# A change to a kernel

A Trainium2 kernel in raw Bass. Each change is traced through the code before it is run; then its result is given, and at the end why.

## The inputs

The reference program's inputs, by name, type and shape:

~~~text
x: float32 [4, 512, 512]
ctx_512: float32 [4, 512, 128]
mask_SxS2_bk1: bool [512, 512]
mask_BxS2_bf0: bool [4, 512]
g_xattn: float32 [1]
g_ffn: float32 [1]
L0_xattn_Wq: float32 [128, 128]
L0_xattn_bq: float32 [128]
L0_xattn_Wk: float32 [128, 128]
L0_xattn_bk: float32 [128]
L0_ffn_Wg: float32 [8, 512]
L0_ffn_W1: float32 [8, 256, 512]
L0_ffn_W2: float32 [8, 512, 256]
L0_ffn_W3: float32 [8, 256, 512]
L0_ffn_bias: float32 [8]
~~~

## The kernel

This version passes the check below. Parts that the changes do not touch are left out, as marked.

~~~python
from contextlib import ExitStack
import concourse.bass as bass
from concourse import mybir
F32 = mybir.dt.float32
F32R = mybir.dt.float32r
BF16 = mybir.dt.bfloat16
U8 = mybir.dt.uint8
I32 = mybir.dt.int32
U32 = mybir.dt.uint32
ALU = mybir.AluOpType
ACT = mybir.ActivationFunctionType
AX_X = mybir.AxisListType.X
ds = bass.ds
P = 128
EPS = 1e-5
MASKED = -1e30
LOWEST = -1e29
SCRATCH = 2048
SPARE = 2 * P
def flamingo_routed_block(nc, x, ctx_t, wqk_t, bqk, gains_bias, attn_mask, key_mask, wg_t, w13, w2, out):
    B, S, D = x.shape
    E = w13.shape[1]
    KC = D // P
    NT = S // P
    TOK = B * S
    TILES = TOK // P
    FC = w2.shape[2] // D
    F = FC * P
    W13 = KC * 2 * F
    W2 = FC * D
    REGION = TOK
    LIST = 2 * TILES + E - 1
    XR = 6
    XG = 3
    GROUPS = (7, 4, 5)
    START = (0, 7, 11)
    END = (7, 11, 16)
    MOST = max(GROUPS)
    SEGMENTS = (7, 8, LIST - 15)
    FIRST = (0, 7, 15, LIST)
    READY = (7, 11, TILES)
    UNITS = 3 * E
    PIECE = W13 // 2
    SPLITS = (1, 1, 2, 2, 1, 2, 1, 2, 1, 1, 1, 2, 1, 1, 2, 1)
    LO_BY_POOL = (0, 1, 2, 4, 6, 7, 9, 10)
    LOADS = {0: (2,), 1: (3,), 2: (4,), 4: (5,), 5: (6,), 6: (7,), 7: (8,), 8: (9, 10, 11), 9: (12,), 10: (13,), 11: (14,),
             12: (15,)}
    SCATTERS = {9: (0, 0, 3), 10: (0, 3, 6), 11: (0, 6, 10), 12: (0, 10, 14)}
    LATE_SCATTERS = {0: (1, 6, 8), 4: (2, 0, 2), 5: (2, 2, 3), 6: (2, 3, 5), 7: (2, 5, 6), 8: (2, 6, 8), 9: (2, 8, 9),
                     10: (2, 9, 10)}
    SPINS = 5
    SLOT_SEMS = 16
    ROWS = (E - 1) * REGION + LIST * P
    RPP = ROWS // P
    assert (B, S, D, E, FC) == (4, 512, 512, 8, 2) and ROWS % P == 0
    with ExitStack() as ctx:
        def sb(name, shape, dt=F32):
            return ctx.enter_context(nc.sbuf_tensor(name, shape, dt))
        def psum(name):
            return ctx.enter_context(nc.psum_tensor(name, [P, 512], F32))
        def sem(name):
            return ctx.enter_context(nc.semaphore(name))
        ctx.enter_context(nc.allow_low_precision(reason="sums of small whole numbers"))
        xn_rows = nc.dram_tensor("xn_rows", [TOK + SPARE, D], F32)
        table = nc.dram_tensor("slot_table", [ROWS, 2], I32)
        w13_hi = sb("w13_hi", [P, E * W13], F32R)
        w13_lo = sb("w13_lo", [P, E * W13], F32R)
        w2_hi = sb("w2_hi", [P, E * W2], F32R)
        w2_lo = sb("w2_lo", [P, E * W2], F32R)
        rows = sb("rows", [P, 2 * XG, D])
        xg = rows[:, 0:XG]
        y = rows[:, XG:XG + 2]
        gate = rows[:, XG + 2].rearrange("p (r s) -> p r s", r=2)
        xt_hi = sb("xt_hi", [P, 2, KC, P], F32R)
        xt_lo = sb("xt_lo", [P, 2, KC, P], F32R)
        gt_hi = sb("gt_hi", [P, F], F32R)
        gt_lo = sb("gt_lo", [P, F], F32R)
        slot = sb("slot", [P, LIST, 2], I32)
        first_phase = w2_hi[:].bitcast(F32)
        def early(first, n):
            return first_phase[:, first * D:(first + n) * D]
        zero_rows = early(0, 1)
        attn_u8 = early(1, 1).bitcast(U8).rearrange("p (t s) -> p t s", t=NT)
        slot_number = early(2, 1)[:, 0:RPP].bitcast(I32)
        key_u8 = early(2, 1)[0:B, 2 * P:2 * P + S // 4].bitcast(U8)
        table_start = early(3, 1)[:, 0:2 * RPP].bitcast(I32).rearrange("p (i c) -> p i c", c=2)
        ctx_sb = early(6, 1)
        q_sb = early(7, 1)
# ... lines 89 to 98 left out
        earlier = sb("earlier", [P, P], BF16)
        ones = sb("ones", [P, P], BF16)
        before = sb("before", [P, E, E], BF16)
        minus_half = sb("minus_half", [P, NT])
        choice = sb("choice", [P, 2, E], I32)
        region_start = sb("region_start", [P, E], I32)
        tile_edge = sb("tile_edge", [P, TILES + 1], I32)
        position = sb("position", [P, LIST], I32)
        ones_row = sb("ones_row", [P, E])
        bn1 = sb("bn1", [P, NT, 6])
# ... lines 109 to 115 left out
        rgain = sb("rgain", [P, NT])
        sum2 = sb("sum2", [P, NT])
        nmean2 = sb("nmean2", [P, NT])
        sqsum2 = sb("sqsum2", [P, NT])
        tg = sb("tg", [P, 2])
        half_gain = sb("half_gain", [P, 1])
        sig = sb("sig", [P, MOST, E])
        sc = sb("sc", [P, MOST, E])
        compared = sb("compared", [P, 2, MOST, E, E], BF16)
        rank = sb("rank", [P, MOST, E])
        chosen = sb("chosen", [P, TILES, E], BF16)
        chosen_sum = sb("chosen_sum", [P, E], BF16)
        wsum = sb("wsum", [P, MOST])
        wrec = sb("wrec", [P, MOST])
        wts = sb("wts", [P, MOST, E])
        slots_all = sc
        is_choice = sb("is_choice", [P, MOST, 2, E])
        parts = sb("parts", [P, MOST, 2, E])
        slot_index = sb("slot_index", [P, 2, MOST, 2], U32)
        entry = sb("entry", [P, TILES, 2, 2], I32)
        used = sb("used", [P, len(SEGMENTS), E])
        compared_f32 = compared[:].rearrange("p c t e f -> p (c t e f)").bitcast(F32)
        full_tiles = compared_f32[:, 0:E * TILES].rearrange("p (e t) -> p e t", e=E)
        passed = compared_f32[:, 0:SEGMENTS[-1] * (E - 1)].rearrange("p (i e) -> p i e", e=E - 1)
        small = [compared_f32[:, 200 + 8 * n:208 + 8 * n] for n in range(5)]
        n_tiles, unused, tiles_up_to, taken = small[0:4]
        row_step = small[4][:, 0:E - 1]
        first_row = compared_f32[:, 240:240 + SEGMENTS[-1]]
        row_sum = compared_f32[:, 280:280 + SEGMENTS[-1]]
        list_expert = sb("list_expert", [P, LIST], I32)
        list_row = sb("list_row", [P, LIST], I32)
        list_landed = sb("list_landed", [P, LIST], I32)
        landed_base = sb("landed_base", [P, LIST + 1], I32)
        bank = [psum(f"bank{i}") for i in range(8)]
        ps_s = bank[0:2]
        ps_neg, ps_t, ps_early, ps_q, ps_k, ps_l = bank[2:]
        ps_pos = (ps_early[:, 0:(MOST + 1) * E], ps_neg[:, 0:(MOST + 1) * E], ps_l[:, 2 * P:2 * P + (MOST + 1) * E])
# ... lines 153 to 168 left out
        s_entry_out = [sem(f"s_entry_out{g}") for g in range(len(GROUPS))]
        s_slot_in = [sem(f"s_slot_in{r}") for r in range(SLOT_SEMS)]
        s_xg_in = [sem(f"s_xg_in{r}") for r in range(XG)]
        s_add = [sem(f"s_add{r}") for r in range(2)]
        s_set = sem("s_set")
        s_const = sem("s_const")
        s_numbers = sem("s_numbers")
        s_ident_bf = sem("s_ident_bf")
        s_table_start = sem("s_table_start")
# ... lines 178 to 207 left out
        s_wt = sem("s_wt")
        s_slots = sem("s_slots")
        s_ls = sem("s_ls")
        s_list = sem("s_list")
        s_xlo = sem("s_xlo")
        s_gate = sem("s_gate")
        s_gated = sem("s_gated")
        s_gt = sem("s_gt")
        s_proj = sem("s_proj")
        s_scores = sem("s_scores")
        s_neg = sem("s_neg")
        s_xpose = sem("s_xpose")
        s_logits = sem("s_logits")
        s_pos = sem("s_pos")
        s_x = sem("s_x")
        s_h = sem("s_h")
        s_g = sem("s_g")
        s_o = sem("s_o")
        RT = 6
        WT = 8
        LS = 14
        CONSTS = 13
        EXPERTS_LISTED = (1, 4, 7)
        ROWS_LISTED = (2, 5, 8)
        LANDED_LISTED = (3, 6, 9)
        def segment(i):
            return sum(i >= first for first in FIRST[1:-1])
        def group_ending(tile):
            return END.index(tile + 1) if tile + 1 in END else None
        def units_in(step):
            done = sum(SPLITS[:step])
            return range(done, done + SPLITS[step])
        def raw(unit):
            first, n = (w13_lo, unit) if unit < 2 * E else (w2_lo, unit - 2 * E)
            return first[:, n * PIECE:(n + 1) * PIECE].bitcast(F32)
        def high(unit):
            first, n = (w13_hi, unit) if unit < 2 * E else (w2_hi, unit - 2 * E)
            return first[:, n * PIECE:(n + 1) * PIECE]
        def low(unit):
            first, n = (w13_lo, unit) if unit < 2 * E else (w2_lo, unit - 2 * E)
            return first[:, n * PIECE:(n + 1) * PIECE]
        def lo_by_dve(unit):
            return unit not in LO_BY_POOL
        def x_row(tile):
            return rows[:, (tile + 2) % XR]
        def normed_row(tile):
            if tile == TILES - 1:
                return x_row(TILES - 3)
            return early(15, 1) if tile % 2 == 0 else early(13, 1)
        def normed_columns(tile):
            row = x_row(TILES - 2) if tile == TILES - 1 else early(12, 1)
            return row.rearrange("p (k s) -> p k s", k=KC)
        block = ctx.enter_context(nc.Block())
        @block.sync
        def _(sp):
            def load_ctx(b):
                if b > 0:
                    sp.wait_ge(s_proj, 2 * b)
                sp.dma_start(ctx_sb[:], ctx_t[b]).then_inc(s_ctx_in, 16)
            def load_x(tile):
                b, t = divmod(tile, NT)
                sp.dma_start(x_row(tile), x[b, t * P:(t + 1) * P, :]).then_inc(s_x_in[tile % XR], 16)
            def store_x1(tile):
                sp.wait_ge(s_x1, tile + 1)
                sp.dma_start(out[SPARE + tile * P:SPARE + (tile + 1) * P, :], x_row(tile)).then_inc(s_x1_out[tile % XR], 16)
            def store_xn(tile):
                sp.wait_ge(s_xn, tile + 1)
                sp.dma_start(xn_rows[SPARE + tile * P:SPARE + (tile + 1) * P, :], normed_row(tile)).then_inc(s_xn_out[tile % 2], 16)
            def reuse_x(tile):
                sp.wait_ge(s_x1_out[tile % XR], 16 * (tile // XR + 1))
                load_x(tile + XR)
            def load_slots(i):
                if i >= SLOT_SEMS:
                    sp.wait_ge(s_slot_in[i % SLOT_SEMS], 16 * (i // SLOT_SEMS))
                if i >= FIRST[2] + 4:
                    sp.wait_ge(s_x, i - 8)
                row = sp.value_load(list_row[0:1, i:i + 1], min_val=0, max_val=ROWS - P)
                sp.dma_start(slot[:, i, :], table[ds(row, P), :]).then_inc(s_slot_in[i % SLOT_SEMS], 16)
            def listed(k):
                sp.wait_ge(s_list, ROWS_LISTED[k])
                for g, n in enumerate(GROUPS):
                    if END[g] <= READY[k]:
                        sp.wait_ge(s_entry_out[g], 16 * 2 * n)
            sp.dma_start(wqk_sb[:], wqk_t).then_inc(s_wqk_in, 16)
            load_ctx(0)
            load_x(0)
            sp.dma_start(bqk_sb[:], bqk).then_inc(s_bqk_in, 16)
            sp.dma_start(key_u8, key_mask).then_inc(s_key_in, 16)
            load_x(1)
            sp.dma_start(gb_sb[:], gains_bias.partition_broadcast(P)).then_inc(s_gains_in, 16)
            for tile in range(2, XR):
                load_x(tile)
            sp.dma_start(wg_sb[:], wg_t).then_inc(s_wg_in, 16)
            load_ctx(1)
            sp.wait_ge(s_set, 1)
            for first in range(0, SPARE, P):
                sp.dma_start(xn_rows[first:first + P, :], zero_rows).then_inc(s_start_out, 16)
                sp.dma_start(out[first:first + P, :], zero_rows).then_inc(s_start_out, 16)
            sp.wait_ge(s_table_start, 2)
            sp.dma_start(table[:].rearrange("(p i) c -> p (i c)", p=P),
                         table_start.rearrange("p i c -> p (i c)")).then_inc(s_start_out, 16)
            for step in range(TILES + 2):
                if 2 <= step:
                    store_xn(step - 2)
                if 2 <= step and step - 2 + XR < TILES:
                    reuse_x(step - 2)
                if step == TILES - 1:
                    listed(0)
                    for i in range(4):
                        load_slots(i)
                if 1 <= step <= TILES:
                    store_x1(step - 1)
                if step % NT == 3 and step // NT + 2 < B:
                    load_ctx(step // NT + 2)
                if step == TILES - 1:
                    for i in range(4, FIRST[1]):
                        load_slots(i)
            for k in (1, 2):
# ... lines 326 to 329 left out
        def _(pool):
            def row_scales(step):
# ... lines 332 to 334 left out
                if last:
                    pool.wait_ge(s_sq, step)
                    pool.tensor_scalar(variances[:, ring, 1:2], sqsum2[:, (step - 1) % NT:(step - 1) % NT + 1], 1.0 / D, EPS,
                                       ALU.mult, ALU.add).then_inc(s_ve2, 1)
                if first:
                    pool.wait_ge(s_mv1, step + 3)
                    pool.tensor_scalar(variances[:, ring, 0:1], mv1[:, ring, 1:2], EPS, float(P), ALU.add,
                                       ALU.mult).then_inc(s_ve1, 1)
                    pool.wait_ge(s_ve1, step + 3)
                if last:
# ... lines 345 to 347 left out
            def row_done(tile):
                pool.wait_ge(s_xn, tile + 1)
                pool.wait_ge(s_x1_out[tile % XR], 16 * (tile // XR + 1))
            def normed(tile):
                col = slice(tile % NT, tile % NT + 1)
                if tile == TILES - 1:
                    row_done(TILES - 3)
                elif tile >= 2:
                    pool.wait_ge(s_xpose, tile - 1)
                    pool.wait_ge(s_xn_out[tile % 2], 16 * (tile // 2))
                pool.wait_ge(s_rstd, tile + 4)
                pool.tensor_scalar(normed_row(tile), x_row(tile), nmean2[:, col], rstds[:, (tile + 3) % NT, 1:2],
                                   ALU.add, ALU.mult).then_inc(s_xn, 1)
            def split_lo(unit):
                pool.wait_ge(s_hi, unit + 1)
                pool.tensor_tensor(low(unit), raw(unit), high(unit).bitcast(F32), ALU.subtract).then_inc(s_lo_pool, 1)
            def enter_slots(g, first, last):
                pool.wait_ge(s_slots, 2 * g + 2)
                if g == 0:
                    pool.wait_ge(s_start_out, 80)
                for t, c in ((n // 2, n % 2) for n in range(first, last)):
                    pool.indirect_dma_start(
                        out=table[:, :], out_offset=bass.IndirectOffsetOnAxis(ap=slot_index[:, g % 2, t, c:c + 1], axis=0),
                        in_=entry[:, START[g] + t, c, :], in_offset=None).then_inc(s_entry_out[g], 16)
            def gather(i):
                if i in FIRST:
                    for r in range(2):
                        pool.wait_ge(s_xn_out[r], 16 * len(range(r, READY[segment(i)], 2)))
                pool.wait_ge(s_slot_in[i % SLOT_SEMS], 16 * (i // SLOT_SEMS + 1))
                if i >= XG:
                    pool.wait_ge(s_x, i - XG + 1)
                else:
                    row_done(TILES - XR + i)
                pool.indirect_dma_start(
                    out=xg[:, i % XG, :], out_offset=None, in_=xn_rows[0:SPARE + P * READY[segment(i)], :],
                    in_offset=bass.IndirectOffsetOnAxis(ap=slot[:, i, 0:1].bitcast(U32), axis=0),
                ).then_inc(s_xg_in[i % XG], 16)
            def add_rows(i):
# ... lines 386 to 388 left out
                if i >= 3:
                    pool.wait_ge(s_list, LANDED_LISTED[segment(i)])
                    landed = pool.value_load(list_landed[0:1, i:i + 1], min_val=16, max_val=16 * LIST)
                pool.wait_ge(s_y, i + 1)
                if i >= 2:
                    pool.wait_ge(s_add[i % 2], 16 * (i // 2))
                if i >= 3:
                    pool.wait_ge(s_add[(i - 1) % 2], landed)
                elif i > 0:
                    pool.wait_ge(s_add[(i - 1) % 2], 16)
                pool.indirect_dma_start(
                    out=out[0:SPARE + P * READY[segment(i)], :],
                    out_offset=bass.IndirectOffsetOnAxis(ap=slot[:, i, 0:1].bitcast(U32), axis=0),
                    in_=y[:, i % 2, :], in_offset=None, compute_op=ALU.add).then_inc(s_add[i % 2], 16)
            pool.memset(zero_rows, 0.0).then_inc(s_set, 1)
            pool.memset(ident[:], 0.0).then_inc(s_set, 1)
            pool.memset(earlier[:], 1.0).then_inc(s_set, 1)
            pool.memset(before[:], 1.0).then_inc(s_set, 1)
            pool.iota(slot_number, pattern=[[1, RPP]], base=0, channel_multiplier=RPP).then_inc(s_numbers, 1)
            pool.memset(table_start[:, :, 1], 0).then_inc(s_table_start, 1)
            pool.wait_ge(s_set, 4)
            pool.affine_select(out=ident[:], in_=ident[:], compare_op=ALU.not_equal, fill=1.0, base=0,
                               pattern=[[-1, P]], channel_multiplier=1).then_inc(s_const, 1)
            pool.memset(minus_half[:], -0.5).then_inc(s_const, 1)
            pool.affine_select(out=earlier[:], in_=earlier[:], compare_op=ALU.is_gt, fill=0.0, base=0,
                               pattern=[[1, P]], channel_multiplier=-1).then_inc(s_const, 1)
            pool.affine_select(out=before[:], in_=before[:], compare_op=ALU.is_gt, fill=0.0, base=0,
                               pattern=[[1, E], [-1, E]], channel_multiplier=0).then_inc(s_const, 1)
            pool.memset(ones[:], 1.0).then_inc(s_const, 1)
            pool.memset(ones_row[:], 1.0).then_inc(s_const, 1)
            pool.memset(used[:, 0, :], 0.0).then_inc(s_const, 1)
            pool.iota(entry[:], pattern=[[P, TILES], [0, 4]], base=SPARE, channel_multiplier=1).then_inc(s_const, 1)
            pool.iota(choice[:], pattern=[[1, 2], [0, E]], base=0, channel_multiplier=0).then_inc(s_const, 1)
            pool.iota(region_start[:], pattern=[[REGION, E]], base=0, channel_multiplier=0).then_inc(s_const, 1)
            pool.iota(tile_edge[:], pattern=[[P, TILES + 1]], base=0, channel_multiplier=0).then_inc(s_const, 1)
            pool.iota(landed_base[:], pattern=[[16, (LIST + 1) // 2], [0, 2]], base=0,
                      channel_multiplier=0).then_inc(s_const, 1)
            pool.iota(position[:], pattern=[[1, LIST]], base=0, channel_multiplier=0).then_inc(s_const, 1)
            pool.wait_ge(s_const, CONSTS)
            row_scales(-2)
            row_scales(-1)
            for step in range(TILES):
                row_scales(step)
                if step >= 1:
                    normed(step - 1)
                    for unit in units_in(step - 1):
                        if unit in LO_BY_POOL:
                            split_lo(unit)
                if step in SCATTERS:
                    enter_slots(*SCATTERS[step])
# ... lines 439 to 456 left out
        def _(act):
            def project(b):
                for i, (bank_, to) in enumerate(((ps_q, q_sb), (ps_k, k_sb))):
                    act.wait_ge(s_proj, 2 * b + i + 1)
                    if b > 0 and i == 0:
                        act.wait_ge(s_scores, b * NT)
                    act.activation(to, bank_[:], ACT.Identity, bias=bqk_sb[:, i:i + 1]).then_inc(s_qk, 1)
            def exponentials(tile):
                t = tile % NT
                act.wait_ge(s_nb, tile + 1)
                act.activation(ps_s[tile % 2][:], prob, ACT.Exp, bias=nbias[:, t:t + 1],
                               scale=rstds[:, t, 0:1], accum_out=prob_sum[:, t:t + 1]).then_inc(s_exp, 1)
            def squares(tile):
                t = tile % NT
                act.wait_ge(s_nmean, tile + 1)
                act.activation(ps_s[tile % 2][:], x_row(tile), ACT.Square, bias=nmean2[:, t:t + 1],
                               accum_out=sqsum2[:, t:t + 1]).then_inc(s_sq, 1)
            def transposed(tile):
                act.wait_ge(s_xpose, tile + 1)
                if tile >= 1:
                    act.wait_ge(s_logits, tile)
                if tile == TILES - 1:
                    row_done(TILES - 2)
                act.copy(normed_columns(tile).rearrange("p k s -> p (k s)"), ps_t[:]).then_inc(s_xt, 1)
# ... lines 481 to 502 left out
            def router_tanh(g):
                n = GROUPS[g]
                act.wait_ge(s_logits, END[g])
                if g > 0:
                    act.wait_ge(s_wt, WT * g)
                act.activation(sig[:, 0:n].rearrange("p t e -> p (t e)"), ps_l[:, 0:n * E], ACT.Tanh,
                               scale=0.5).then_inc(s_lt, 1)
            def gathered_hi(i):
                act.wait_ge(s_x, i + 1)
                if i >= 2:
                    act.wait_ge(s_h, i - 1)
                act.copy(xt_hi[:, i % 2].rearrange("p k s -> p (k s)"), ps_x[i % 2][:]).then_inc(s_xhi, 1)
            def hidden_tanh(i):
                act.wait_ge(s_h, i + 1)
                if i >= 2:
                    act.wait_ge(s_g, i - 1)
                elif i == 0:
                    row_done(TILES - 1)
                act.activation(gate[:, i % 2, :], ps_h[i % 2][:, 0:F], ACT.Tanh, scale=0.5).then_inc(s_th, 1)
            def weighted_rows(i):
                act.wait_ge(s_o, i + 1)
                if i >= 2:
                    act.wait_ge(s_add[i % 2], 16 * (i // 2))
                else:
                    row_done(TILES - 3 + i)
                    if i == 0:
                        act.wait_ge(s_xpose, TILES)
                        act.wait_ge(s_xn_out[1], 16 * (TILES // 2))
                    else:
                        act.wait_ge(s_logits, TILES)
                act.activation(y[:, i % 2, :], ps_o[i % 2][:], ACT.Copy, scale=slot[:, i, 1:2].bitcast(F32)).then_inc(s_y, 1)
            def row_done(tile):
                act.wait_ge(s_xn, tile + 1)
                act.wait_ge(s_x1_out[tile % XR], 16 * (tile // XR + 1))
            def load_weights(n):
                e = n % E
                to, of, width = (w13_lo, w13, W13) if n < E else (w2_lo, w2, W2)
                act.dma_start(to[:, e * width:(e + 1) * width].bitcast(F32), of[:, e, :]).then_inc(s_w_in[e], 16)
# ... lines 541 to 553 left out
            for step in range(TILES):
# ... lines 555 to 560 left out
                if step == END[0] + 1:
                    router_tanh(0)
                elif step == END[1] + 1:
                    router_tanh(1)
                squares(step)
# ... lines 566 to 571 left out
            transposed(TILES - 2)
            split_hi(UNITS - 2)
            gathered_hi(0)
            transposed(TILES - 1)
            gathered_hi(1)
            split_hi(UNITS - 1)
            for i in range(LIST):
                hidden_tanh(i)
# ... lines 580 to 587 left out
        def _(dve):
            def first_stats(tile):
                col = slice(tile % NT, tile % NT + 1)
                dve.wait_ge(s_x_in[tile % XR], 16 * (tile // XR + 1))
                dve.bn_stats(bn1[:, tile % NT, :], x_row(tile)).then_inc(s_bn1, 1)
                dve.wait_ge(s_bn1, tile + 1)
                dve.bn_aggr(mv1[:, tile % NT, :], bn1[:, tile % NT, :]).then_inc(s_mv1, 1)
            def scores(tile):
                t = tile % NT
                dve.wait_ge(s_scores, tile + 1)
                dve.scalar_tensor_tensor(out=prob, in0=x_row(tile), scalar=mv1[:, t, 0:1],
                                         in1=ps_s[tile % 2][:], op0=ALU.subtract, op1=ALU.mult).then_inc(s_z, 1)
                dve.wait_ge(s_z, tile + 1)
                dve.wait_ge(s_neg, tile + 1)
                dve.tensor_tensor_reduce(prob, prob, ps_neg[:], 1.0, LOWEST, ALU.add,
                                         ALU.max, zmax[:, t:t + 1]).then_inc(s_zmax, 1)
            def score_bias(tile):
                t = tile % NT
                dve.wait_ge(s_zmax, tile + 1)
                dve.wait_ge(s_rstd, tile + 1)
                dve.tensor_scalar(nbias[:, t:t + 1], zmax[:, t:t + 1], rstds[:, t, 0:1], -1.0, ALU.mult,
                                  ALU.mult).then_inc(s_nb, 1)
            def residual(tile):
                t = tile % NT
                col = slice(t, t + 1)
                row = x_row(tile)
                dve.wait_ge(s_exp, tile + 1)
                dve.reciprocal(rden[:, col], prob_sum[:, col]).then_inc(s_rden, 1)
                dve.wait_ge(s_rden, tile + 1)
                dve.tensor_scalar(rgain[:, col], rden[:, col], tg[:, 0:1], None, ALU.mult).then_inc(s_rgain, 1)
                dve.wait_ge(s_rgain, tile + 1)
                dve.scalar_tensor_tensor(out=row, in0=ps_s[tile % 2][:], scalar=rgain[:, col], in1=row, op0=ALU.mult,
                                         op1=ALU.add, accum_out=sum2[:, col]).then_inc(s_x1, 1)
                dve.wait_ge(s_x1, tile + 1)
                dve.tensor_scalar(nmean2[:, col], sum2[:, col], -1.0 / D, None, ALU.mult).then_inc(s_nmean, 1)
            def rank_step(g, step, instruction):
                instruction.then_inc(s_rt, 1)
                dve.wait_ge(s_rt, RT * g + step)
            def router_ranks(g):
                n = GROUPS[g]
                full = [P, n, E, E]
                gate_bias = gb_sb[:, 2:2 + E].unsqueeze(1).to_broadcast([P, n, E])
                other = sc[:, 0:n].unsqueeze(2).to_broadcast(full)
                own = sc[:, 0:n].unsqueeze(3).to_broadcast(full)
                above = compared[:, 0, 0:n]
                ties = compared[:, 1, 0:n]
                dve.wait_ge(s_lt, g + 1)
                if g > 0:
                    dve.wait_ge(s_slots, 2 * g)
                rank_step(g, 1, dve.tensor_scalar(sig[:, 0:n], sig[:, 0:n], 0.5, 0.5, ALU.mult, ALU.add))
                rank_step(g, 2, dve.tensor_tensor(sc[:, 0:n], sig[:, 0:n], gate_bias, ALU.add))
                dve.tensor_tensor(above, other, own, ALU.is_gt).then_inc(s_rt, 1)
                rank_step(g, 4, dve.tensor_tensor(ties, other, own, ALU.is_equal))
                rank_step(g, 5, dve.tensor_tensor(ties, ties, before[:].unsqueeze(1).to_broadcast(full), ALU.mult))
                rank_step(g, 6, dve.tensor_tensor(above, above, ties, ALU.add))
                dve.tensor_reduce(rank[:, 0:n], above, AX_X, ALU.add).then_inc(s_chosen, 1)
                dve.wait_ge(s_chosen, 3 * g + 1)
                dve.tensor_scalar(chosen[:, START[g]:END[g], :], rank[:, 0:n], 2.0, None, ALU.is_lt).then_inc(s_chosen, 1)
                if g > 0:
                    dve.wait_ge(s_pos, g)
                    dve.tensor_reduce(chosen_sum[:], chosen[:, 0:START[g], :].rearrange("p t e -> p e t"), AX_X,
                                      ALU.add).then_inc(s_chosen, 1)
                else:
                    dve.memset(chosen_sum[:], 0.0).then_inc(s_chosen, 1)
            def weight_step(g, step, instruction):
                instruction.then_inc(s_wt, 1)
                dve.wait_ge(s_wt, WT * g + step)
            def router_weights(g):
                n = GROUPS[g]
                both = [P, n, 2, E]
                weight_step(g, 1, dve.scalar_tensor_tensor(out=wts[:, 0:n], in0=rank[:, 0:n], scalar=2.0, in1=sig[:, 0:n],
                                                           op0=ALU.is_lt, op1=ALU.mult))
                weight_step(g, 2, dve.tensor_reduce(wsum[:, 0:n], wts[:, 0:n], AX_X, ALU.add))
                weight_step(g, 3, dve.reciprocal(wrec[:, 0:n], wsum[:, 0:n]))
                dve.scalar_tensor_tensor(out=wts[:, 0:n], in0=wts[:, 0:n], scalar=half_gain[:],
                                         in1=wrec[:, 0:n].unsqueeze(2).to_broadcast([P, n, E]), op0=ALU.mult,
                                         op1=ALU.mult).then_inc(s_wt, 1)
                weight_step(g, 5, dve.tensor_tensor(is_choice[:, 0:n], rank[:, 0:n].unsqueeze(2).to_broadcast(both),
                                                    choice[:].unsqueeze(1).to_broadcast(both), ALU.is_equal))
                weight_step(g, 6, dve.tensor_tensor(parts[:, 0:n], is_choice[:, 0:n],
                                                    wts[:, 0:n].unsqueeze(2).to_broadcast(both), ALU.mult))
                dve.tensor_reduce(entry[:, START[g]:END[g], :, 1].bitcast(F32), parts[:, 0:n], AX_X,
                                  ALU.add).then_inc(s_slots, 1)
            one = slice(0, 1)
            def list_step(k, step, instruction):
                instruction.then_inc(s_ls, 1)
                dve.wait_ge(s_ls, LS * k + step)
            def router_slots(g):
                n = GROUPS[g]
                last = g == len(GROUPS) - 1
                counts = ps_pos[g][one, n * E:(n + 1) * E].unsqueeze(2).to_broadcast([1, E, TILES])
                edges = tile_edge[one, 0:TILES] if last else tile_edge[one, 1:TILES + 1]
                dve.wait_ge(s_pos, g + 1)
                weight_step(g, 7, dve.tensor_tensor(slots_all[:, 0:n],
                                                    ps_pos[g][:, 0:n * E].rearrange("p (t e) -> p t e", t=n),
                                                    region_start[:].unsqueeze(1).to_broadcast([P, n, E]), ALU.add))
                if END[g] in READY:
                    list_step(READY.index(END[g]), 1,
                              dve.tensor_tensor(full_tiles[one], counts, edges.unsqueeze(1).to_broadcast([1, E, TILES]),
                                                ALU.is_gt if last else ALU.is_ge))
                dve.wait_ge(s_slots, 2 * g + 1)
                weight_step(g, 8, dve.tensor_tensor(parts[:, 0:n], is_choice[:, 0:n],
                                                    slots_all[:, 0:n].unsqueeze(2).to_broadcast([P, n, 2, E]), ALU.mult))
                if g >= 2:
                    dve.wait_ge(s_entry_out[g - 2], 16 * 2 * GROUPS[g - 2])
                dve.tensor_reduce(slot_index[:, g % 2, 0:n], parts[:, 0:n], AX_X, ALU.add).then_inc(s_slots, 1)
            def list_tiles(k):
                n, first = SEGMENTS[k], FIRST[k]
                tiles = slice(first, first + n)
                each = [1, n, E - 1]
                list_step(k, 2, dve.tensor_reduce(n_tiles[one], full_tiles[one], AX_X, ALU.add))
                list_step(k, 3, dve.tensor_tensor(unused[one], n_tiles[one], used[one, k, :], ALU.subtract))
                list_step(k, 4, dve.tensor_tensor_scan(tiles_up_to[one], ones_row[one], unused[one], 0.0, ALU.mult, ALU.add))
                list_step(k, 5, dve.tensor_tensor(passed[one, 0:n], position[one, 0:n].unsqueeze(2).to_broadcast(each),
                                                  tiles_up_to[one, 0:E - 1].unsqueeze(1).to_broadcast(each), ALU.is_ge))
                dve.tensor_reduce(list_expert[one, tiles], passed[one, 0:n], AX_X, ALU.add).then_inc(s_list, 1)
                list_step(k, 6, dve.tensor_tensor(row_step[one], used[one, k, 1:E], n_tiles[one, 0:E - 1], ALU.subtract))
                list_step(k, 7, dve.tensor_scalar(row_step[one], row_step[one], float(P), float(REGION), ALU.mult, ALU.add))
                dve.wait_ge(s_list, EXPERTS_LISTED[k])
                list_step(k, 8, dve.tensor_tensor(passed[one, 0:n], passed[one, 0:n],
                                                  row_step[one].unsqueeze(1).to_broadcast(each), ALU.mult))
                list_step(k, 9, dve.tensor_scalar(first_row[one, 0:n], position[one, 0:n], used[one, k, 0:1], float(P),
                                                  ALU.add, ALU.mult))
                list_step(k, 10, dve.tensor_reduce(row_sum[one, 0:n], passed[one, 0:n], AX_X, ALU.add))
                dve.tensor_tensor(list_row[one, tiles], row_sum[one, 0:n], first_row[one, 0:n], ALU.add).then_inc(s_list, 1)
                begin = max(first, 1)
                behind, m = slice(begin, first + n), first + n - begin
                dve.wait_ge(s_list, ROWS_LISTED[k])
                list_step(k, 11, dve.tensor_tensor(row_sum[one, 0:m], list_expert[one, behind],
                                                   list_expert[one, begin - 1:first + n - 1], ALU.not_equal))
                dve.scalar_tensor_tensor(out=list_landed[one, behind], in0=row_sum[one, 0:m], scalar=16.0,
                                         in1=landed_base[one, begin - 1:first + n - 1], op0=ALU.mult,
                                         op1=ALU.add).then_inc(s_list, 1)
                if k + 1 < len(SEGMENTS):
                    list_step(k, 12, dve.tensor_scalar(taken[one], tiles_up_to[one], float(n), None, ALU.min))
                    list_step(k, 13, dve.tensor_tensor(used[one, k + 1, :], used[one, k, :], taken[one], ALU.add))
                    list_step(k, 14, dve.tensor_tensor(used[one, k + 1, 1:E], used[one, k + 1, 1:E], taken[one, 0:E - 1],
                                                       ALU.subtract))
            def gathered_lo(i):
                dve.wait_ge(s_xhi, i + 1)
                dve.tensor_tensor(xt_lo[:, i % 2].rearrange("p k s -> p (k s)"), ps_x[i % 2][:],
                                  xt_hi[:, i % 2].rearrange("p k s -> p (k s)").bitcast(F32),
                                  ALU.subtract).then_inc(s_xlo, 1)
            def gate_rows(i):
                dve.wait_ge(s_th, i + 1)
                dve.scalar_tensor_tensor(out=gate[:, i % 2, :], in0=gate[:, i % 2, :], scalar=1.0, in1=ps_h[i % 2][:, 0:F],
                                         op0=ALU.add, op1=ALU.mult).then_inc(s_gate, 1)
                dve.wait_ge(s_gate, i + 1)
                dve.tensor_tensor(gate[:, i % 2, :], gate[:, i % 2, :], ps_h[i % 2][:, F:2 * F], ALU.mult).then_inc(s_gated, 1)
            def gated_transposed(i):
                dve.wait_ge(s_g, i + 1)
                if i > 0:
                    dve.wait_ge(s_o, i)
                dve.tensor_copy(gt_hi[:], ps_g[:, 0:F]).then_inc(s_gt, 1)
                dve.wait_ge(s_gt, 2 * i + 1)
                dve.tensor_tensor(gt_lo[:], ps_g[:, 0:F], gt_hi[:].bitcast(F32), ALU.subtract).then_inc(s_gt, 1)
            def split_lo(unit):
                dve.wait_ge(s_hi, unit + 1)
                dve.tensor_tensor(low(unit), raw(unit), high(unit).bitcast(F32), ALU.subtract).then_inc(s_lo_dve, 1)
            dve.wait_ge(s_numbers, 1)
            dve.tensor_scalar(table_start[:, :, 0], slot_number, SPARE - 1, None,
                              ALU.bitwise_and).then_inc(s_table_start, 1)
            dve.wait_ge(s_key_in, 16)
            dve.tensor_scalar(key_neg, key_u8, MASKED, None, ALU.mult).then_inc(s_key_neg, 1)
            dve.wait_ge(s_const, CONSTS)
            dve.tensor_copy(ident_bf[:], ident[:]).then_inc(s_ident_bf, 1)
# ... lines 754 to 757 left out
            for step in range(TILES):
                scores(step)
                score_bias(step)
                if step == 1:
                    dve.tensor_scalar(half_gain[:], tg[:, 1:2], 0.5, None, ALU.mult).then_inc(s_hg, 1)
                    dve.wait_ge(s_hg, 1)
                if step > 0:
                    for unit in units_in(step - 1):
                        if lo_by_dve(unit):
                            split_lo(unit)
                if step + 3 < TILES:
                    first_stats(step + 3)
                residual(step)
                if step == END[0] + 1:
                    router_ranks(0)
                    router_weights(0)
                elif step == END[0] + 2:
                    router_slots(0)
                    list_tiles(0)
            router_ranks(1)
            router_weights(1)
            gathered_lo(0)
            router_slots(1)
            gathered_lo(1)
            for unit in range(2 * E + 5, UNITS):
                split_lo(unit)
            for i in range(LIST):
                gate_rows(i)
                if i + 2 < LIST:
                    gathered_lo(i + 2)
                gated_transposed(i)
                if i == 0:
                    list_tiles(1)
                elif i == 2:
                    router_ranks(2)
                elif i == 3:
                    router_weights(2)
                    router_slots(2)
                elif i == 4:
                    list_tiles(2)
        @block.tensor
        def _(pe):
            def project(b):
                pe.wait_ge(s_ctx_in, 16 * (b + 1))
                if b > 0:
                    pe.wait_ge(s_qk, 2 * b)
                for i, bank_ in enumerate((ps_q, ps_k)):
                    pe.matmul(bank_[:], wqk_sb[:, i * P:(i + 1) * P], ctx_sb, start=True, stop=True).then_inc(s_proj, 1)
            def scores(tile):
                b, t = divmod(tile, NT)
                pe.wait_ge(s_qk, 2 * b + 2)
                if tile >= 2:
                    pe.wait_ge(s_sq, tile - 1)
                pe.matmul(ps_s[tile % 2][:], q_sb[:, t * P:(t + 1) * P], k_sb, start=True, stop=True).then_inc(s_scores, 1)
            def masks(tile):
                b, t = divmod(tile, NT)
                if tile > 0:
                    pe.wait_ge(s_zmax, tile)
                if b == 0:
                    pe.wait_ge(s_attn_neg, t + 1)
                pe.matmul(ps_neg[:], ident_bf[:], attn_neg[:, t, :], start=True, stop=False)
                pe.matmul(ps_neg[:], ident_bf[0:B, b:b + 1].to_broadcast([B, P]), key_neg, start=False,
                          stop=True).then_inc(s_neg, 1)
            def spin(projected):
                pe.wait_ge(s_qk, 2 * projected)
                for _ in range(SPINS):
                    pe.matmul(ps_q[:], ident_bf[:], attn_neg[:, 0, :], start=True, stop=True)
            def transpose(tile):
                pe.wait_ge(s_xn, tile + 1)
                if tile >= 1:
                    pe.wait_ge(s_xt, tile)
                for k in range(KC):
                    mm = pe.transpose(ps_t[:, k * P:(k + 1) * P], normed_row(tile)[:, k * P:(k + 1) * P], ident[:])
                mm.then_inc(s_xpose, 1)
            def logits(tile):
                g = sum(tile >= end for end in END)
                t = tile - START[g]
                pe.wait_ge(s_xt, tile + 1)
                if t == 0 and g > 0:
                    pe.wait_ge(s_lt, g)
                for k in range(KC):
                    mm = pe.matmul(ps_l[:, t * E:(t + 1) * E], normed_columns(tile)[:, k, :], wg_sb[:, k, :], start=(k == 0),
                                   stop=(k == KC - 1))
                mm.then_inc(s_logits, 1)
            def positions(g):
# ... lines 843 to 845 left out
                pe.wait_ge(s_chosen, 3 * g + 3)
                pe.wait_ge(s_slots, 2 * g)
                if g == 1:
                    pe.wait_ge(s_zmax, TILES)
# ... lines 850 to 861 left out
            def expert(i):
                if i in FIRST:
                    pe.wait_ge(s_list, EXPERTS_LISTED[segment(i)])
                return pe.value_load(list_expert[0:1, i:i + 1], min_val=0, max_val=E - 1)
            def gathered(i):
                pe.wait_ge(s_xg_in[i % XG], 16 * (i // XG + 1))
                if i >= 2:
                    pe.wait_ge(s_xlo, i - 1)
                elif i == 1:
                    pe.wait_ge(s_qk, 2 * B)
                else:
                    pe.wait_ge(s_slots, 2)
                    pe.wait_ge(s_ls, 1)
                for k in range(KC):
                    mm = pe.transpose(ps_x[i % 2][:, k * P:(k + 1) * P], xg[:, i % XG, k * P:(k + 1) * P], ident[:])
                mm.then_inc(s_x, 1)
            def hidden(i, e):
# ... lines 879 to 883 left out
                for k in range(KC):
                    hi = w13_hi[:, ds(e * W13 + k * 2 * F, 2 * F)]
                    lo = w13_lo[:, ds(e * W13 + k * 2 * F, 2 * F)]
                    pe.matmul(ps_h[i % 2][:], xt_hi[:, i % 2, k, :], hi, start=(k == 0), stop=False)
                    pe.matmul(ps_h[i % 2][:], xt_hi[:, i % 2, k, :], lo, start=False, stop=False)
                    mm = pe.matmul(ps_h[i % 2][:], xt_lo[:, i % 2, k, :], hi, start=False, stop=(k == KC - 1))
                mm.then_inc(s_h, 1)
            def gate_transpose(i):
                pe.wait_ge(s_gated, i + 1)
                if i > 0:
                    pe.wait_ge(s_gt, 2 * i)
                else:
                    pe.wait_ge(s_slots, 4)
                for c in range(FC):
                    mm = pe.transpose(ps_g[:, c * P:(c + 1) * P], gate[:, i % 2, c * P:(c + 1) * P], ident[:])
                mm.then_inc(s_g, 1)
            def output(i, e):
                pe.wait_ge(s_gt, 2 * i + 2)
                if i >= 2:
                    pe.wait_ge(s_y, i - 1)
                elif i == 1:
                    pe.wait_ge(s_xt, TILES)
                else:
                    pe.wait_ge(s_lo_dve, sum(lo_by_dve(unit) for unit in range(UNITS)))
                for c in range(FC):
                    cols = slice(c * P, (c + 1) * P)
                    hi = w2_hi[:, ds(e * W2 + c * D, D)]
                    lo = w2_lo[:, ds(e * W2 + c * D, D)]
                    pe.matmul(ps_o[i % 2][:], gt_hi[:, cols], hi, start=(c == 0), stop=False)
                    pe.matmul(ps_o[i % 2][:], gt_hi[:, cols], lo, start=False, stop=False)
# ... lines 914 to 945 left out
            pe.wait_ge(s_lo_dve, sum(lo_by_dve(unit) for unit in range(2 * E)))
            last, e = None, expert(0)
            for i in range(LIST):
                hidden(i, e)
# ... lines 950 to 967 left out
def kernel(x, ctx_512, mask_SxS2_bk1, mask_BxS2_bf0, g_xattn, g_ffn, L0_xattn_Wq, L0_xattn_bq, L0_xattn_Wk,
# ... lines 969 to 973 left out
    B, S, D = x.shape
    E, F, _ = L0_ffn_W1.shape
    fc, kc = F // P, D // P
    def hidden_layout(w):
        return np.asarray(w).reshape(E, F, kc, P).transpose(3, 0, 2, 1)
# ... lines 979 to 994 left out
    ins = [nc.dram_tensor(n, a.shape, mybir.dt.from_np(a.dtype), kind="ExternalInput").ap()
           for n, a in arrays.items()]
    out = nc.dram_tensor("out", (B * S + SPARE, D), F32, kind="ExternalOutput").ap()
# ... lines 998 to 1001 left out
~~~

## The check

Each version is built for the chip and then run in the instruction-level simulator with its race detector on. The run must end, and the outputs must be finite and agree with the reference within bounds. A version can fail by a data race, a semaphore race, a deadlock, NaN or inf, wrong values, a read of memory that it has not written, or a refusal by the build. The simulator fills memory that was never written with NaN and refuses most reads of bytes that still belong to an earlier tile. The race detector takes semaphore waits and drains, with what follows from them, as order. Queue order serves between TensorE's matmuls and transposes, except in the row-tile case below; on another engine it does not order a compute instruction's write after an earlier compute instruction's read, whatever the distance. It also counts as data races, when nothing orders them, two engines on one PSUM bank and 32-partition quadrant, reads included; two matmuls from different row tiles of one tiling mode into one bank and quadrant; and two Pool instructions in which different Q7 cores both read or both write the same 16 partitions, the cores being counted from each operand's start partition. A wait on an engine's compute instruction covers its earlier compute instructions. Most reads of SBUF or PSUM bytes last written under another tensor's name are refused, padding included.

## Change 1, to the kernel above

~~~diff
--- before.py
+++ after.py
@@ -63,6 +63,7 @@
         ctx.enter_context(nc.allow_low_precision(reason="sums of small whole numbers"))
         xn_rows = nc.dram_tensor("xn_rows", [TOK + SPARE, D], F32)
         table = nc.dram_tensor("slot_table", [ROWS, 2], I32)
+        by_place = table[:].rearrange("(p i) c -> p i c", p=P)
         w13_hi = sb("w13_hi", [P, E * W13], F32R)
         w13_lo = sb("w13_lo", [P, E * W13], F32R)
         w2_hi = sb("w2_hi", [P, E * W2], F32R)
@@ -131,6 +132,8 @@
         slots_all = sc
         is_choice = sb("is_choice", [P, MOST, 2, E])
         parts = sb("parts", [P, MOST, 2, E])
+        slot_of, place = rank[:, :, 0:2].bitcast(I32), rank[:, :, 2:4].bitcast(I32)
+        by_tile = rank[:, :, 4:6]
         slot_index = sb("slot_index", [P, 2, MOST, 2], U32)
         entry = sb("entry", [P, TILES, 2, 2], I32)
         used = sb("used", [P, len(SEGMENTS), E])
@@ -224,7 +227,7 @@
         s_g = sem("s_g")
         s_o = sem("s_o")
         RT = 6
-        WT = 8
+        WT = 11
         LS = 14
         CONSTS = 13
         EXPERTS_LISTED = (1, 4, 7)
@@ -281,8 +284,8 @@
                     sp.wait_ge(s_slot_in[i % SLOT_SEMS], 16 * (i // SLOT_SEMS))
                 if i >= FIRST[2] + 4:
                     sp.wait_ge(s_x, i - 8)
-                row = sp.value_load(list_row[0:1, i:i + 1], min_val=0, max_val=ROWS - P)
-                sp.dma_start(slot[:, i, :], table[ds(row, P), :]).then_inc(s_slot_in[i % SLOT_SEMS], 16)
+                column = sp.value_load(list_row[0:1, i:i + 1], min_val=0, max_val=RPP - 1)
+                sp.dma_start(slot[:, i:i + 1, :], by_place[:, ds(column, 1), :]).then_inc(s_slot_in[i % SLOT_SEMS], 16)
             def listed(k):
                 sp.wait_ge(s_list, ROWS_LISTED[k])
                 for g, n in enumerate(GROUPS):
@@ -304,7 +307,7 @@
                 sp.dma_start(xn_rows[first:first + P, :], zero_rows).then_inc(s_start_out, 16)
                 sp.dma_start(out[first:first + P, :], zero_rows).then_inc(s_start_out, 16)
             sp.wait_ge(s_table_start, 2)
-            sp.dma_start(table[:].rearrange("(p i) c -> p (i c)", p=P),
+            sp.dma_start(by_place.rearrange("p i c -> p (i c)"),
                          table_start.rearrange("p i c -> p (i c)")).then_inc(s_start_out, 16)
             for step in range(TILES + 2):
                 if 2 <= step:
@@ -404,7 +407,7 @@
             pool.memset(ident[:], 0.0).then_inc(s_set, 1)
             pool.memset(earlier[:], 1.0).then_inc(s_set, 1)
             pool.memset(before[:], 1.0).then_inc(s_set, 1)
-            pool.iota(slot_number, pattern=[[1, RPP]], base=0, channel_multiplier=RPP).then_inc(s_numbers, 1)
+            pool.iota(slot_number, pattern=[[P, RPP]], base=0, channel_multiplier=1).then_inc(s_numbers, 1)
             pool.memset(table_start[:, :, 1], 0).then_inc(s_table_start, 1)
             pool.wait_ge(s_set, 4)
             pool.affine_select(out=ident[:], in_=ident[:], compare_op=ALU.not_equal, fill=1.0, base=0,
@@ -690,7 +693,11 @@
                                                     slots_all[:, 0:n].unsqueeze(2).to_broadcast([P, n, 2, E]), ALU.mult))
                 if g >= 2:
                     dve.wait_ge(s_entry_out[g - 2], 16 * 2 * GROUPS[g - 2])
-                dve.tensor_reduce(slot_index[:, g % 2, 0:n], parts[:, 0:n], AX_X, ALU.add).then_inc(s_slots, 1)
+                weight_step(g, 9, dve.tensor_reduce(slot_of[:, 0:n], parts[:, 0:n], AX_X, ALU.add))
+                weight_step(g, 10, dve.tensor_scalar(place[:, 0:n], slot_of[:, 0:n], P - 1, None, ALU.bitwise_and))
+                weight_step(g, 11, dve.scalar_tensor_tensor(out=by_tile[:, 0:n], in0=place[:, 0:n], scalar=float(P * RPP - 1),
+                                                            in1=slot_of[:, 0:n], op0=ALU.mult, op1=ALU.add))
+                dve.tensor_scalar(slot_index[:, g % 2, 0:n], by_tile[:, 0:n], 1.0 / P, None, ALU.mult).then_inc(s_slots, 1)
             def list_tiles(k):
                 n, first = SEGMENTS[k], FIRST[k]
                 tiles = slice(first, first + n)
@@ -702,12 +709,12 @@
                                                   tiles_up_to[one, 0:E - 1].unsqueeze(1).to_broadcast(each), ALU.is_ge))
                 dve.tensor_reduce(list_expert[one, tiles], passed[one, 0:n], AX_X, ALU.add).then_inc(s_list, 1)
                 list_step(k, 6, dve.tensor_tensor(row_step[one], used[one, k, 1:E], n_tiles[one, 0:E - 1], ALU.subtract))
-                list_step(k, 7, dve.tensor_scalar(row_step[one], row_step[one], float(P), float(REGION), ALU.mult, ALU.add))
+                list_step(k, 7, dve.tensor_scalar(row_step[one], row_step[one], float(REGION // P), None, ALU.add))
                 dve.wait_ge(s_list, EXPERTS_LISTED[k])
                 list_step(k, 8, dve.tensor_tensor(passed[one, 0:n], passed[one, 0:n],
                                                   row_step[one].unsqueeze(1).to_broadcast(each), ALU.mult))
-                list_step(k, 9, dve.tensor_scalar(first_row[one, 0:n], position[one, 0:n], used[one, k, 0:1], float(P),
-                                                  ALU.add, ALU.mult))
+                list_step(k, 9, dve.tensor_scalar(first_row[one, 0:n], position[one, 0:n], used[one, k, 0:1], None,
+                                                  ALU.add))
                 list_step(k, 10, dve.tensor_reduce(row_sum[one, 0:n], passed[one, 0:n], AX_X, ALU.add))
                 dve.tensor_tensor(list_row[one, tiles], row_sum[one, 0:n], first_row[one, 0:n], ALU.add).then_inc(s_list, 1)
                 begin = max(first, 1)
@@ -776,19 +783,20 @@
                     list_tiles(0)
             router_ranks(1)
             router_weights(1)
+            split_lo(2 * E + 5)
+            split_lo(2 * E + 6)
             gathered_lo(0)
             router_slots(1)
             gathered_lo(1)
-            for unit in range(2 * E + 5, UNITS):
-                split_lo(unit)
+            list_tiles(1)
             for i in range(LIST):
                 gate_rows(i)
                 if i + 2 < LIST:
                     gathered_lo(i + 2)
+                if i == 0:
+                    split_lo(2 * E + 7)
                 gated_transposed(i)
-                if i == 0:
-                    list_tiles(1)
-                elif i == 2:
+                if i == 2:
                     router_ranks(2)
                 elif i == 3:
                     router_weights(2)
~~~

### Trace

1. Hunks in order.
 - `by_place` is a DRAM view of `table`, [128, RPP, 2].
 - `slot_of`, `place` and `by_tile` are views into `rank`, columns 0:2, 2:4 and 4:6, the first two as I32.
 - `WT` goes from 8 to 11.
 - `load_slots` reads one column of `by_place` instead of 128 consecutive rows.
 - The start store uses `by_place`.
 - The iota of `slot_number` becomes step P along the row and 1 per partition.
 - `router_slots` gains three `s_wt` steps and a final scaling into `slot_index`.
 - `list_tiles` steps 7 and 9 lose their factor P.
 - On VectorE, `split_lo` of units 21 and 22 goes before `gathered_lo(0)`, `list_tiles(1)` before the expert loop, and unit 23 into trip 0.

2. Numbers. TOK = 2048, TILES = 16, LIST = 39, REGION = 2048. ROWS = 7·2048 + 39·128 = 19328 and RPP = 151. Slot s has place p = s mod 128 and tile j = s div 128, and its new table row is 151p + j. Do writer, initial fill and reader all agree on that?

3. Writer. Step 11 gives place·(128·151 − 1) + slot = 19328p + 128j, and the last instruction multiplies by 1/128, giving 151p + j. The largest intermediate is 127·19328 + 128·150 = 2473856, below 2^24. VectorE computes in fp32 and the Trainium skill states integers are exact below 2^24. The factor 1/128 is a power of two and the result a whole number, so the cast to U32 loses nothing. Slot 0 gives 0; slot 19327 gives 151·127 + 150 = 19327, inside the table.

4. Initial fill. Row 151p + i of the table gets `slot_number[p, i]` & 255, now (128i + p) & 255. That is the same slot-number mask as before, moved to the new place. Within one tile the 128 spare rows are distinct, so an unfilled tile repeats no row in the accumulating DMA. The view `by_place.rearrange("p i c -> p (i c)")` merges contiguous dims and equals the former destination.

5. Reader. Column c must be 16·expert + tile. The former `row_step` was (used − n_tiles)·128 + 2048, the new one (used − n_tiles) + 16.0; the former `first_row` was (position + used)·128, the new one position + used. Each is the old value over 128. The largest value is 7·16 + 38 = 150 = RPP − 1, the bound given to `value_load`. `slot[:, i:i+1, :]` is [128, 1, 2], the shape of `by_place[:, ds(column, 1), :]`. Partition stays in dim 0 on the SBUF side. Writer and reader agree.

6. Are the new operands legal? `slot_of` is a same-size bitcast with step, as in `entry[:, START[g]:END[g], :, 1].bitcast(F32)`. `parts` [P, n, 2, 8] reduced over X gives [P, n, 2]. The AND is I32 to I32 with an integer immediate 127, as in the `table_start` line. The multiply-add takes I32 inputs and writes fp32, converted in and out. All are SBUF operands starting at partition 0, so no quadrant mismatch appears.

7. Is `rank` dead when `slot_of` overwrites it? Its last readers are the `chosen` compare, step 1 and step 5, the `is_choice` compare. Step 5 waits `WT * g + 5` before step 6, and a wait covers earlier instructions, so steps 7 to 9 are behind all three. The following `rank` write, in `router_ranks(g + 1)`, stands behind `dve.wait_ge(s_slots, 2 * g)`, whose last increment is the scaling that reads `by_tile`. Every new read was written under the name `rank` just before: 9 writes `slot_of`, the wait on 9 precedes 10, the wait on 10 precedes 11, the wait on 11 precedes the scaling.

8. Count of `s_wt`. Per group: 1, 2, 3, the unwaited fourth, 5, 6, 7, 8, 9, 10, 11. That is eleven, matching `WT`. Group 0 ends at 11, group 1 at 22, group 2 at 33. `router_tanh(1)` waits for 11 at ScalarE step 12, while `router_slots(0)` runs at VectorE step 9. `router_tanh(2)` waits for 22, reached inside `router_slots(1)`, the same call that reached 16. Its own call site is left out.

9. `slot_index` reuse. For g = 2 the wait on `s_entry_out[0]` at 16·2·7 = 224 still precedes the only write to `slot_index[:, 0]`. The new steps do not touch that tensor.

10. Does an early `split_lo` deadlock? SPLITS sum to 22; the VectorE loop covers units_in(0..14), 0 to 20. Units 21 to 23 remain. `split_lo(22)` waits for `s_hi` 23. ScalarE issues `split_hi(UNITS - 2)` before `gathered_hi(0)`, and the next VectorE call, `gathered_lo(0)`, already needs `s_xhi` 1 from behind it. So the new wait asks for nothing that was not needed there. `positions(1)` needs `s_chosen` 6, incremented in `router_ranks(1)` before these calls. The inside of `split_hi` is left out.

11. `split_lo(23)` now follows `gate_rows(0)` and `gathered_lo(2)`. Does either need it, through TensorE? Before the expert loop TensorE waits only for the units of `range(2 * E)`, and units 21 to 23 lie in w2. `hidden` is partly left out. `output(0)` waits for all 16 VectorE units and `s_gt` 2; `split_lo(23)` precedes `gated_transposed(0)` on VectorE, so both arrive. `split_hi(23)` comes after `gathered_hi(1)` and before `hidden_tanh(0)` on ScalarE, so `gate_rows(0)` already implies it. No cycle closes.

12. `list_tiles(1)` earlier. It needs `full_tiles` from `router_slots(1)`, behind its waited `s_ls` step 1, and `used[:, 1, :]` from `list_tiles(0)`. The splits and `gathered_lo` between touch neither. Its waits are on VectorE's own semaphores. It writes list columns 7 to 14; readers of 0 to 6 use other bytes, and readers of 7 onward wait `s_list` 4, 5 or 6. Step 14's wait precedes `router_ranks(2)` overwriting `compared`.

13. PSUM. The added instructions have no PSUM operand. `gate_transpose(0)` still waits `s_slots` 4, after the reads of `ps_pos[1]`; `gathered(0)` waits `s_slots` 2 and `s_ls` 1.

14. DRAM race between slot loads and later scatters. With segment 0, `load_slots(4)` may be in flight while group 1 scatters. Formerly a load took 1024 consecutive bytes; now it takes 8 bytes every 1208, interleaved with other tiles' entries. Are any bytes shared? A listed tile of an early segment is full (`ALU.is_ge` against the next edge) and later positions lie beyond it, in another column. 7 full tiles exist after 1792 choices: 1792 − 8·127 = 776, above 6·128. For segment 1: 2816 choices give 2816 − 1016 = 1800, above 14·128, so at least 15 full tiles. Rows of 8 bytes are disjoint, thus no shared byte. For filled tiles, `listed` waits the groups' full `s_entry_out`, and the first scatter waits `s_start_out` 80.

15. Weighing. Index arithmetic, counts and orders all close. The riskiest new access is the strided `by_place[:, ds(column, 1), :]` load beside unordered scatters, closed by the `is_ge` test that lists only full tiles; a detector that took the load's whole span would object. The forecast is that the version passes.

Verdict before the run: it passes the check (chance of passing: 81 in 100).

### Result

The version passed the check. It also gave the right result on a Trainium2 chip.

## Why change 1 passed

A near version failed with a data race:

~~~text
RaceCondition: Single-core race (core 0)
READ(out) without proper synchronization with prior op WRITE(out) that updates s_add1 to 304, but this READ only waited on s_add1 >= 288. Both are SDMA packets (numbered per (queue, engine) ring, over the whole run, in the order their producers registered them): prior is packet #108 on SWDGE queue 0 (qPoolDynamic) engine 1; current is packet #109 on SWDGE queue 0 (qPoolDynamic) engine 0: different SDMA engines of one queue, and nothing but a waited semaphore orders packets across engines. Remedy: wait the earlier DMA's semaphore before issuing the later one, or keep every packet of one destina [cut]
[cut]
~~~

From that version to this one:

~~~diff
--- before.py
+++ after.py
@@ -286,5 +286,5 @@
                     sp.wait_ge(s_x, i - 8)
                 column = sp.value_load(list_row[0:1, i:i + 1], min_val=0, max_val=RPP - 1)
-                sp.dma_start(slot[:, i, :], by_place[:, ds(column, 1), :].rearrange("p i c -> p (i c)")).then_inc(s_slot_in[i % SLOT_SEMS], 16)
+                sp.dma_start(slot[:, i:i + 1, :], by_place[:, ds(column, 1), :]).then_inc(s_slot_in[i % SLOT_SEMS], 16)
             def listed(k):
                 sp.wait_ge(s_list, ROWS_LISTED[k])
@@ -408,5 +408,5 @@
             pool.memset(earlier[:], 1.0).then_inc(s_set, 1)
             pool.memset(before[:], 1.0).then_inc(s_set, 1)
-            pool.iota(slot_number, pattern=[[1, RPP]], base=0, channel_multiplier=RPP).then_inc(s_numbers, 1)
+            pool.iota(slot_number, pattern=[[P, RPP]], base=0, channel_multiplier=1).then_inc(s_numbers, 1)
             pool.memset(table_start[:, :, 1], 0).then_inc(s_table_start, 1)
             pool.wait_ge(s_set, 4)
~~~

The riskiest place is the initial fill. From tile 3 on, `add_rows(i)` waits on the semaphore of tile i − 1 only for `landed`, and `list_landed` adds 16 only where neighbouring tiles differ in expert. Two neighbouring tiles of one expert may therefore be in flight together, so their destination rows must be disjoint, including the spare rows of unfilled slots.

Once the table is place-major, row 151p + i stands for slot 128i + p. The line `pool.iota(slot_number, pattern=[[P, RPP]], base=0, channel_multiplier=1)` followed by the mask `SPARE - 1` gives (128i + p) & 255. Neighbouring columns then alternate between rows 0–127 and 128–255.

The near version kept `[[1, RPP]]` with `channel_multiplier=RPP`, giving (151p + i) & 255. The other differing line, the shape of the slot load, names the same bytes in both versions. Rows within one column are still distinct. Neighbouring empty columns share 89 rows, since 151·39 = 5889 = 23·256 + 1.

The message fits tiles 37 and 38. Tile 37 is the nineteenth on `s_add[1]`, 16·19 = 304, and tile 38 waits for `landed_base[37]` = 16·18 = 288, the same-expert value. The printed part names no rows, but they can only be spare rows: a token takes an expert at most once, so two tiles of one expert share no token row, and token rows begin at `SPARE`.

The deciding rule comes from the message and the Trainium skill: being on one queue does not order DMAs across SDMA engines, so accumulates on the same bytes need a wait or an explicit drain between them.

The trace in hindsight. The forecast was right. 

Step 4 decided the place that matters: it derived (128i + p) & 255 and saw the mask unchanged. Its stated reason stops short, though: "Within one tile the 128 spare rows are distinct" also holds for the near version's fill. Disjointness between neighbouring same-expert tiles, which `landed` relies on, was never tested.

Steps 8, 10 and 11 rest partly on left-out lines: the call site of `router_tanh(2)`, `split_hi` and `hidden`. The pass settles in the simulator the open doubts of steps 8, 10, 11 and 15: no deadlock from the early splits, and no objection to the strided loads beside later scatters.

To carry over. When a table of DMA destination indices is laid out anew, recompute the default fill in the new order and check that spare rows are disjoint between any two accumulating DMAs whose wait is relaxed, as well as within one DMA.
